# A change to a kernel

A Trainium2 kernel in Tile. Each change is traced through the code before it is run; then its result is given, and at the end why.

## The inputs

From the reference program:

~~~python
kernel_name = 'mk_xattn_seq_d1_seqx_r4_64a91f'
~~~

The reference program's inputs, by name, type and shape:

~~~text
x: float32 [16, 112, 320]
ctx_2048: float32 [16, 375, 512]
fside_S_0: float32 [112]
L0_xattn_W_q: float32 [320, 320]
L0_xattn_W_k: float32 [512, 320]
L0_xattn_W_v: float32 [512, 320]
L0_xattn_W_k_ip: float32 [512, 320]
L0_xattn_W_v_ip: float32 [512, 320]
L0_xattn_W_out: float32 [320, 320]
L0_xattn_b_out: float32 [320]
~~~

## The kernel

This version passes the check below.

~~~python
from contextlib import ExitStack
import concourse.bass as bass
import concourse.tile as tile
from concourse import mybir
from concourse.masks import make_identity
from concourse._compat import with_exitstack
F32 = mybir.dt.float32
F32R = mybir.dt.float32r
BF16 = mybir.dt.bfloat16
AF = mybir.ActivationFunctionType
ALU = mybir.AluOpType
AX = mybir.AxisListType
PSUM = bass.MemoryType.PSUM
S, C, E, H, DH = 112, 320, 512, 20, 16
TT, NI = 371, 4
TP = TT + 1
XW = NI + TP
EK = E // 128
CK = ((0, 128), (1, 128), (2, 64))
T0 = (0, 116, 244)
TN = (116, 128, 127)
TE = (116, 244, 372)
US = 264
UO = DH + NI
UW = 2 * US + UO + TE[2]
MC = 4
LEAD = 10
STEP = 980.0
EPS = 1e-12
DBG = True
@with_exitstack
def xattn_kernel(ctx: ExitStack, tc: tile.TileContext, x, xT, cT, ipT, ipN, fs,
                 wq, wk, wv, wki, wvi, wo, bo, sel, msk, out):
    nc = tc.nc
    NB = x.shape[0]
    NH = NB * H
    NTOK = ipN.shape[0]
    pe, act, dve, pool, sp = nc.tensor, nc.scalar, nc.vector, nc.gpsimd, nc.sync
    ctx.enter_context(tc.manual_schedule())
    cp = ctx.enter_context(tc.tile_pool(name="cp", bufs=1))
    p1 = ctx.enter_context(tc.tile_pool(name="p1", bufs=1))
    p2 = ctx.enter_context(tc.tile_pool(name="p2", bufs=2))
    p3 = ctx.enter_context(tc.tile_pool(name="p3", bufs=3))
    pn_pool = ctx.enter_context(tc.tile_pool(name="pn", bufs=LEAD + 2))
    psS = ctx.enter_context(tc.tile_pool(name="psS", bufs=2, space=PSUM))
    psT = ctx.enter_context(tc.tile_pool(name="psT", bufs=1, space=PSUM))
    psZ = ctx.enter_context(tc.tile_pool(name="psZ", bufs=2, space=PSUM))
    psM = ctx.enter_context(tc.tile_pool(name="psM", bufs=1, space=PSUM))
    psA = ctx.enter_context(tc.tile_pool(name="psA", bufs=2, space=PSUM))
    todo = {}
    now = [0]
    def at(delay, eng, fn):
        todo.setdefault((now[0] + delay, eng), []).append(fn)
    def run(eng):
        for fn in todo.pop((now[0], eng), []):
            fn()
    def run_all():
        while todo:
            for eng in "avp":
                run(eng)
            now[0] += 1
    class Chain:
        LAG = {"vv": 0, "va": 1, "vm": 2, "vp": 1, "av": 1, "am": 2, "aa": 0, "ma": 0, "mv": 0, "mm": 0,
               "pv": 2, "pp": 1, "pm": 1, "ap": 1, "mp": 1, "pa": 1}
        def __init__(self):
            self.ops, self.ready, self.last = [], 0, None
        def add(self, *ops):
            if not self.ops:
                self.last = None
            self.ops.extend(ops)
        def take(self, eng):
            if not self.ops or self.ops[0][0] != eng:
                return None
            if self.last and now[0] < self.last[1] + self.LAG[self.last[0] + eng]:
                return None
            op = self.ops.pop(0)
            op[1]()
            self.last = (eng, now[0])
            return op[2] if len(op) > 2 else 0
        def drain(self):
            while self.ops:
                self.ops.pop(0)[1]()
    mq, gq, dq = Chain(), Chain(), Chain()
    def trickle(n=1):
        for _ in range(n):
            for q in (mq, gq, dq):
                if q.take("v") is not None:
                    break
    def pA():
        return psA.tile([128, 512], F32, tag="A", name="pa")
    def pM():
        return psM.tile([128, 512], F32, tag="M", name="pm")
    def pcopy(dst, src):
        pool.tensor_scalar(dst, src, 1.0, 1.0, ALU.mult, ALU.mult)
    def slot(u):
        return u[:, 0:3 * US].rearrange("p (k w) -> p k w", w=US)[:, :, 0:DH]
    ident = cp.tile([128, 128], F32, name="ident")
    make_identity(nc, ident)
    identb = cp.tile([128, 128], BF16, name="identb")
    dve.tensor_copy(identb, ident)
    half = cp.tile([128, H], F32, name="half")
    dve.memset(half, 0.5)
    KS = [cp.tile([99, H, XW], BF16, name=f"KS{i}") for i in range(2)]
    QS = [cp.tile([99, H * S + 16], BF16, name=f"QS{i}") for i in range(2)]
    QV = [t[:, 0:H * S].rearrange("p (h s) -> p h s", s=S) for t in QS]
    PL = [cp.tile([128, 3, 128], BF16, name=f"PL{i}") for i in range(3)]
    U = [[cp.tile([128, 2, UW], F32R, name=f"U{i}{j}") for j in range(2)] for i in range(2)]
    Ub = [[cp.tile([128, UW], BF16, name=f"Ub{i}{j}") for j in range(2)] for i in range(2)]
    def fill_constants():
        for t in KS:
            pool.memset(t[96:99], 1.0)
        for t in QS:
            dve.memset(t[0:96, H * S:], 0.0)
        for t in PL:
            dve.memset(t[:, :, S:128], 0.0)
        for i in range(2):
            dve.memset(U[i][0][:, :, UO + TE[0]:US].bitcast(F32), 0.0)
            dve.memset(Ub[i][0][:, UO + TE[0]:US], 0.0)
    def load_split(w, nk, nm):
        rows = w.shape[0]
        raw = p2.tile([128, 4, C], F32, tag="V", name="wraw")
        full = rows // 128
        sp.dma_start(raw[:, 0:full, :], w[0:128 * full].rearrange("(k p) c -> p k c", p=128))
        if rows % 128:
            sp.dma_start(raw[0:rows % 128, full, :], w[128 * full:rows])
        hi = cp.tile([128, nk, C], F32R, name=nm + "h")
        lo = cp.tile([128, nk, C], F32R, name=nm + "l")
        for (p, k0, k1) in ((128, 0, full), (rows % 128, full, full + 1)):
            if p and k1 > k0:
                act.copy(hi[0:p, k0:k1], raw[0:p, k0:k1])
                dve.tensor_tensor(lo[0:p, k0:k1], raw[0:p, k0:k1], hi[0:p, k0:k1].bitcast(F32), ALU.subtract)
        return hi, lo
    fst = cp.tile([S, 1], F32, name="fst")
    bob = cp.tile([S, C], F32, name="bob")
    mskt = cp.tile([80, C], F32, name="mskt")
    iph = cp.tile([128, EK, NTOK], F32R, name="iph")
    ipl = cp.tile([128, EK, NTOK], F32R, name="ipl")
    kip = cp.tile([128, 3, 3, NTOK], BF16, name="kip")
    vip = cp.tile([NTOK, C], F32, name="vip")
    def image_tokens():
        ipTt = p1.tile([128, EK, NTOK], F32, tag="ah", name="ipTt")
        sp.dma_start(ipTt, ipT.rearrange("(k p) t -> p k t", p=128))
        ipNt = p1.tile([NTOK, E], F32, tag="qp", name="ipNt")
        sp.dma_start(ipNt, ipN)
        ss = cp.tile([NTOK, 1], F32, name="ss")
        ipj = p1.tile([NTOK, E], F32, tag="xl", name="ipj")
        dve.scalar_tensor_tensor(out=ipj, in0=ipNt, scalar=1.0, in1=ipNt, op0=ALU.mult, op1=ALU.mult, accum_out=ss)
        pool.tensor_tensor(ss, ss, half[0:NTOK, 0:1], ALU.pow)
        dve.tensor_scalar(ss, ss, EPS, None, ALU.max)
        dve.reciprocal(ss, ss)
        dve.tensor_scalar(ipj, ipNt, ss, None, ALU.mult)
        pt = pA()
        for k in range(EK):
            pe.transpose(pt[:, k * NTOK:(k + 1) * NTOK], ipj[:, k * 128:(k + 1) * 128], ident[0:NTOK, 0:NTOK])
        ptv = pt[:, 0:EK * NTOK].rearrange("p (k t) -> p k t", k=EK)
        act.copy(iph, ptv)
        dve.tensor_tensor(ipl, ptv, iph.bitcast(F32), ALU.subtract)
        wraw = p2.tile([128, 4, C], F32, tag="V", name="wraw")
        sp.dma_start(wraw, wki.rearrange("(k p) c -> p k c", p=128))
        for mt, m in CK:
            ps = pA()
            for k in range(EK):
                pe.matmul(ps[0:m, 0:NTOK], wraw[:, k, 128 * mt:128 * mt + m], ipTt[:, k], start=k == 0, stop=k == EK - 1)
            act.copy(kip[0:m, mt, 0], ps[0:m, 0:NTOK])
            r1 = p1.tile([128, NTOK], F32, tag="kr", name="kr")
            dve.tensor_tensor(r1[0:m], ps[0:m, 0:NTOK], kip[0:m, mt, 0], ALU.subtract)
            dve.tensor_copy(kip[0:m, mt, 1], r1[0:m])
            dve.tensor_tensor(kip[0:m, mt, 2], r1[0:m], kip[0:m, mt, 1], ALU.subtract)
        wraw = p2.tile([128, 4, C], F32, tag="V", name="wraw")
        sp.dma_start(wraw, wvi.rearrange("(k p) c -> p k c", p=128))
        ps = pA()
        for k in range(EK):
            pe.matmul(ps[0:NTOK, 0:C], ipTt[:, k], wraw[:, k], start=k == 0, stop=k == EK - 1)
        act.copy(vip, ps[0:NTOK, 0:C])
    V, QP, RAW, XR, XS = {}, {}, {}, {}, {}
    NM, LS, IPS, ZT, QQ, RL, N2 = {}, {}, {}, {}, {}, {}, {}
    PN, PF, PH, SP_, ZP, TPs = {}, {}, {}, {}, {}, {}
    ready = set()
    seen = {"T": -1, "Z": -1, "K": -1, "U": -1, "M": -1}
    def fetch_ctx(b):
        for k in range(EK):
            raw = p1.tile([128, TP], F32, tag="craw", name="craw", bufs=4)
            sp.dma_start(raw, cT[b, 128 * k:128 * k + 128])
            RAW[b, k] = raw
    def fetch_x(g):
        w = min(2, NB - 2 * g) * S
        raw = p1.tile([128, 3, 2 * S], F32, tag="xr", name="xr")
        sp.dma_start(raw[:, 0:2, 0:w], xT[0:256, 2 * g * S:2 * g * S + w].rearrange("(k p) t -> p k t", p=128))
        sp.dma_start(raw[0:64, 2, 0:w], xT[256:320, 2 * g * S:2 * g * S + w])
        XR[g] = raw
    def qsplit(g):
        w = min(2, NB - 2 * g) * S
        raw = XR.pop(g)
        xh = p1.tile([128, 3, 2 * S], F32R, tag="xh", name="xh")
        xl = p1.tile([128, 3, 2 * S], F32R, tag="xl", name="xl")
        XS[g] = xh, xl
        for k0, k1, p in ((0, 2, 128), (2, 3, 64)):
            at(0, "a", lambda k0=k0, k1=k1, p=p: act.copy(xh[0:p, k0:k1, 0:w], raw[0:p, k0:k1, 0:w]))
            at(0, "v", lambda k0=k0, k1=k1, p=p: dve.tensor_tensor(
                xl[0:p, k0:k1, 0:w], raw[0:p, k0:k1, 0:w], xh[0:p, k0:k1, 0:w].bitcast(F32), ALU.subtract))
        at(0, "p", lambda: ready.add(("x", g)))
    def qproj(g):
        w = min(2, NB - 2 * g) * S
        while ("x", g) not in ready:
            yield -1
        xh, xl = XS.pop(g)
        QP[g] = qp = p1.tile([128, 3, 3, 2 * S], BF16, tag="qp", name="qp")
        for mt, m in CK:
            ps = pA()
            n = 0
            for k, p in CK:
                for a, b in ((WQh, xh), (WQl, xh), (WQh, xl)):
                    pe.matmul(ps[0:m, 0:w], a[0:p, k, 128 * mt:128 * mt + m], b[0:p, k, 0:w], start=n == 0, stop=n == 8)
                    n += 1
                    yield 105
            def evac(mt=mt, m=m, ps=ps):
                r1 = p1.tile([128, 2 * S], F32, tag="qr", name="qr", bufs=2)
                q1, q2, q3 = (qp[0:m, mt, j, 0:w] for j in range(3))
                at(0, "a", lambda: act.activation(q1, ps[0:m, 0:w], AF.Copy, scale=0.25))
                at(0, "v", lambda: dve.scalar_tensor_tensor(out=r1[0:m, 0:w], in0=ps[0:m, 0:w], scalar=0.25, in1=q1,
                                                            op0=ALU.mult, op1=ALU.subtract))
                at(1, "a", lambda: act.copy(q2, r1[0:m, 0:w]))
                at(1, "p", lambda: pool.tensor_tensor(q3, r1[0:m, 0:w], q2, ALU.subtract))
            evac()
    def qstack(b):
        qp, c0 = QP[b // 2], (b % 2) * S
        assert seen["T"] >= H * (b - 1) - 1
        for mt, m in CK:
            for r, c in enumerate((0, 0, 1, 1, 0, 2)):
                sp.dma_start(out=QV[b % 2][16 * r:16 * r + 16, 8 * mt:8 * mt + m // 16], in_=qp[0:m, mt, c, c0:c0 + S])
    Xh = [p1.tile([128, XW], F32R, tag=f"Xh{k}", name=f"Xh{k}") for k in range(EK)]
    Xl = [p1.tile([128, XW], F32R, tag=f"Xl{k}", name=f"Xl{k}") for k in range(EK)]
    def split(b, k):
        raw = RAW.pop((b, k))
        e, n = ((pool, "p") if k % 2 else (dve, "v"))
        at(0, "a", lambda: act.copy(Xh[k][:, NI:XW], raw))
        at(0, "a", lambda: act.copy(Xh[k][:, 0:NI], iph[:, k, NI * b:NI * b + NI]))
        at(0, n, lambda: e.tensor_tensor(Xl[k][:, NI:XW], raw, Xh[k][:, NI:XW].bitcast(F32), ALU.subtract))
        at(0, "p", lambda: pcopy(Xl[k][:, 0:NI], ipl[:, k, NI * b:NI * b + NI].bitcast(F32)))
        at(0, "p", lambda: ready.add((b, k)))
        if k == EK - 1 and b + 1 < NB:
            at(2, "p", lambda: fetch_ctx(b + 1))
    def kvg(b):
        if b % 2 == 0:
            qsplit(b // 2)
        if b % 2 == 0:
            yield from qproj(b // 2)
            if 2 * (b // 2 + 1) < NB:
                at(2, "p", lambda: fetch_x(b // 2 + 1))
        for mt, m in CK:
            ps = pA()
            n = 0
            for k in range(EK):
                while (b, k) not in ready:
                    yield -1
                for a, x_ in ((WKh, Xh), (WKl, Xh), (WKh, Xl)):
                    pe.matmul(ps[0:m, 0:TP], a[:, k, 128 * mt:128 * mt + m], x_[k][:, NI:XW], start=n == 0, stop=n == 11)
                    n += 1
                    yield 158
            def evac(mt=mt, m=m, ps=ps):
                kp = p2.tile([128, 3, XW], BF16, tag="kp", name="kp")
                r1 = p1.tile([128, TP], F32, tag="kr1", name="kr1", bufs=2)
                k1, k2, k3 = (kp[0:m, j, NI:XW] for j in range(3))
                def stack(*rows):
                    assert seen["T"] >= H * (b - 1) - 1
                    for r, c in rows:
                        sp.dma_start(out=KS[b % 2][16 * r:16 * r + 16, 8 * mt:8 * mt + m // 16, :], in_=kp[0:m, c, :])
                at(0, "a", lambda: act.copy(k1, ps[0:m, 0:TP]))
                at(0, "v", lambda: dve.tensor_tensor(r1[0:m], ps[0:m, 0:TP], k1, ALU.subtract))
                at(0, "p", lambda: pcopy(kp[0:m, :, 0:NI], kip[0:m, mt, :, NI * b:NI * b + NI]))
                at(0, "p", lambda: stack((0, 0), (2, 0), (5, 0)))
                at(1, "a", lambda: act.copy(k2, r1[0:m]))
                at(1, "p", lambda: pool.tensor_tensor(k3, r1[0:m], k2, ALU.subtract))
                at(1, "p", lambda: stack((1, 1), (3, 1)))
                at(2, "p", lambda: stack((4, 2)))
                if mt == 2:
                    at(2, "p", lambda: (seen.update(K=b), DBG and print("K", b, "at step", now[0])))
                if mt == 0:
                    at(2, "p", lambda: qstack(b))
            while mt == 0 and seen["T"] < H * (b - 1) - 1:
                yield -1
            evac()
        while seen["Z"] < H * (b - 1) - 1:
            yield -1
        V[b] = Vt = p2.tile([128, 3, C], F32, tag="V", name="V")
        u, ub = U[b % 2][0], Ub[b % 2][0]
        for t in range(3):
            c0, w = NI + T0[t], NI + TE[t]
            ps = pA()
            n = 0
            for k in range(EK):
                for a, x_ in ((Xh, Xh), (Xh, Xl), (Xl, Xh)):
                    pe.matmul(ps[:, 0:w], a[k][:, c0:c0 + 128], x_[k][:, 0:w], start=n == 0, stop=n == 11)
                    n += 1
                    yield max(w / 2.4, 107)
            def evac(t=t, c0=c0, w=w, ps=ps):
                s0 = US * t + DH
                hi, lo = u[:, 0, s0:s0 + w], u[:, 1, s0:s0 + w]
                for (d0, d1, sc) in ((0, c0, 1.0), (c0, w, 0.5)):
                    at(0, "a", lambda d0=d0, d1=d1, sc=sc: act.activation(hi[:, d0:d1], ps[:, d0:d1], AF.Copy, scale=sc))
                    at(0, "v", lambda d0=d0, d1=d1, sc=sc: dve.scalar_tensor_tensor(
                        out=lo[:, d0:d1], in0=ps[:, d0:d1], scalar=sc, in1=hi[:, d0:d1].bitcast(F32),
                        op0=ALU.mult, op1=ALU.subtract))
                at(1, "p", lambda: pcopy(ub[:, s0:s0 + w], hi.bitcast(F32)))
            evac()
            ps = pA()
            n = 0
            for k in range(EK):
                for a, x_ in ((Xh, WVh), (Xh, WVl), (Xl, WVh)):
                    pe.matmul(ps[:, 0:C], a[k][:, c0:c0 + 128], x_[:, k], start=n == 0, stop=n == 11)
                    n += 1
                    if t == 2 and n % 3 == 0 and b + 1 < NB:
                        split(b + 1, k)
                    yield 135
            at(0, "a", lambda t=t, ps=ps: act.copy(Vt[:, t], ps[:, 0:C]))
        def last():
            slots_hi(H * b)
            slots_lo(H * b)
            pool.dma_start(out=U[b % 2][1], in_=u)
            sp.dma_start(out=Ub[b % 2][1], in_=ub)
            seen["U"] = b
            if DBG: print("U", b, "at step", now[0])
        at(1, "p", last)
    def scores_mm(i):
        b, h = divmod(i, H)
        SP_[i] = ps = psS.tile([128, 512], F32, tag="S", name="pss")
        pe.matmul(ps[:, 0:NI + TT], QS[b % 2][0:96, h * S:h * S + 128], KS[b % 2][0:96, h, 0:NI + TT],
                  start=True, stop=True)
    def scores_max(i):
        b, h = divmod(i, H)
        if h == 0:
            NM[b] = p3.tile([S, H], F32, tag="nm", name="nm")
            LS[b] = p3.tile([S, H], F32, tag="ls", name="ls")
        dve.tensor_reduce(NM[b][:, h:h + 1], SP_[i][0:S, NI:NI + TT], AX.X, ALU.max, negate=True)
        if h % MC == MC - 1:
            max_rows(i)
    def scores_ip(i):
        b, h = divmod(i, H)
        if h == 0:
            IPS[b] = p3.tile([S, H, NI], F32, tag="ips", name="ips")
        act.copy(IPS[b][:, h], SP_[i][0:S, 0:NI])
    def scores_exp(i):
        b, h = divmod(i, H)
        PN[i] = pn = pn_pool.tile([S, TP], F32, tag="pn", name="pn")
        act.activation(pn[:, 0:TT], SP_.pop(i)[0:S, NI:NI + TT], AF.Exp, bias=NM[b][:, h:h + 1],
                       accum_out=LS[b][:, h:h + 1])
    def max_rows(i):
        b, h = divmod(i, H)
        h0 = h - MC + 1
        nmv = NM[b][:, h0:h + 1]
        m3 = p2.tile([S, 3, MC], BF16, tag="m3", name="m3")
        r = p2.tile([S, MC], F32, tag="mr", name="mr")
        mT = p2.tile([3 * MC, S], BF16, tag="mT", name="mT")
        box = []
        def tr():
            box.append(psM.tile([128, 1024], BF16, tag="M", name="pm"))
            pe.transpose(box[0][0:3 * MC, 0:S], m3.rearrange("p a b -> p (a b)"), identb[0:S, 0:S])
        def ev():
            act.copy(mT, box[0][0:3 * MC, 0:S])
            sp.dma_start(out=QV[b % 2][96:99, h0:h + 1], in_=mT)
            seen["M"] = i
        mq.add(("v", lambda: dve.tensor_copy(m3[:, 0], nmv)),
               ("v", lambda: dve.tensor_tensor(r, nmv, m3[:, 0], ALU.subtract)),
               ("v", lambda: dve.tensor_copy(m3[:, 1], r)),
               ("v", lambda: dve.tensor_tensor(m3[:, 2], r, m3[:, 1], ALU.subtract)),
               ("m", tr, 100), ("a", ev))
    def probs_mm(i):
        b, h = divmod(i, H)
        assert seen["M"] >= i
        seen["T"] = i
        TPs[i] = pt = psT.tile([128, 512], F32, tag="T", name="pt")
        for k in range(3):
            pe.matmul(pt[:, k * S:(k + 1) * S], KS[b % 2][0:99, h, NI + T0[k]:NI + T0[k] + 128],
                      QV[b % 2][0:99, h], start=True, stop=True)
    def probs_exp(i):
        PF[i] = pf = p2.tile([128, 3, S], F32, tag="pf", name="pf")
        act.activation(pf, TPs.pop(i)[:, 0:3 * S].rearrange("p (k s) -> p k s", k=3), AF.Exp)
    def probs_hi(i):
        ph = p2.tile([128, 3, S], F32R, tag="ph", name="ph", bufs=3)
        dve.tensor_copy(ph, PF[i])
        PH[i] = (ph, PL[i % 3])
    def probs_lo(i):
        ph, pl = PH[i]
        pool.tensor_tensor(pl[:, :, 0:S], PF.pop(i), ph.bitcast(F32), ALU.subtract)
    def slots_hi(i):
        b, h = divmod(i, H)
        u, ub = U[b % 2][i % 2], Ub[b % 2][i % 2]
        vs = V[b][:, :, DH * h:DH * h + DH]
        act.copy(slot(u[:, 0]), vs)
        act.copy(slot(ub), vs)
    def slots_lo(i):
        b, h = divmod(i, H)
        u = U[b % 2][i % 2]
        vs = V[b][:, :, DH * h:DH * h + DH]
        pool.tensor_tensor(slot(u[:, 1]), vs, slot(u[:, 0]).bitcast(F32), ALU.subtract)
    PLAN = (("l", 2), ("h0", 2), ("h0", 0), ("l", 1), ("h1", 2), ("h0", 1), ("h1", 1), ("h1", 0), ("l", 0))
    def mix_mm(i):
        b, h = divmod(i, H)
        ph, pl = PH.pop(i)
        seen["Z"] = i
        u, ub = U[b % 2][i % 2], Ub[b % 2][i % 2]
        ZP[i] = z = psZ.tile([128, 512], F32, tag="Z", name="pz")
        for n, (kind, k) in enumerate(PLAN):
            w, kk, c0 = UO + TE[k], TN[k], US * k
            st, sto = n == 0, n == len(PLAN) - 1
            if kind == "l":
                pe.matmul(z[:, 0:w], pl[0:kk, k], ub[0:kk, c0:c0 + w], start=st, stop=sto)
            else:
                pe.matmul(z[0:S, 0:w], ph[0:kk, k], u[0:kk, int(kind[1]), c0:c0 + w], start=st, stop=sto)
    def mix_out(i):
        b, h = divmod(i, H)
        if h == 0:
            QQ[b] = p2.tile([S, H], F32, tag="qq", name="qq")
        z = ZP.pop(i)
        jk = p1.tile([S, TT], BF16, tag="jk", name="jk")
        dve.scalar_tensor_tensor(out=jk, in0=z[0:S, UO:UO + TT], scalar=1.0, in1=PN.pop(i)[:, 0:TT],
                                 op0=ALU.mult, op1=ALU.mult, accum_out=QQ[b][:, h:h + 1])
        if h % 5 == 4:
            norm(b, h - 4)
    def mix_text(i):
        b, h = divmod(i, H)
        if h == 0:
            ZT[b] = p2.tile([S, H, UO], F32, tag="zt", name="zt")
        act.copy(ZT[b][:, h], ZP[i][0:S, 0:UO])
    def norm(b, h0):
        if h0 == 0:
            RL[b] = p2.tile([S, H], F32, tag="rl", name="rl")
            N2[b] = p2.tile([S, H], F32, tag="n2", name="n2")
        hs = slice(h0, h0 + 5)
        rl, n2, ls, qq = RL[b][:, hs], N2[b][:, hs], LS[b][:, hs], QQ[b][:, hs]
        gq.add(("v", lambda: dve.reciprocal(rl, ls)),
               ("v", lambda: dve.scalar_tensor_tensor(out=n2, in0=qq, scalar=2.0, in1=rl, op0=ALU.mult, op1=ALU.mult)),
               ("v", lambda: dve.tensor_tensor(n2, n2, rl, ALU.mult)),
               ("v", lambda: dve.tensor_scalar(n2, n2, 0.0, None, ALU.max)),
               ("p", lambda: pool.tensor_tensor(n2, n2, half[0:S, 0:5], ALU.pow)))
    def finish(b):
        zt, ips, rl, n2 = ZT.pop(b), IPS.pop(b), RL.pop(b), N2.pop(b)
        fu = p2.tile([S, H, NI], F32, tag="fu", name="fu")
        m4 = p2.tile([S, H], F32, tag="m4", name="m4")
        xt = p1.tile([S, C], F32, tag="xt", name="xt")
        at_ = p1.tile([S, H, DH], F32, tag="at", name="at")
        atf = at_.rearrange("p h d -> p (h d)")
        selt = p1.tile([NTOK, 80], F32, tag="selt", name="selt")
        vbd = p1.tile([80, C], F32, tag="vbd", name="vbd")
        pipT = p1.tile([80, S], F32, tag="pipT", name="pipT")
        ah = p1.tile([128, 3, S], F32R, tag="ah", name="ah")
        al = p1.tile([128, 3, S], F32R, tag="al", name="al")
        ps = {}
        def bc(t, n):
            return t.unsqueeze(2).to_broadcast((S, H, n))
        def start():
            sp.dma_start(selt, sel[:, 80 * b:80 * b + 80])
            sp.dma_start(xt, x[b])
            dve.tensor_tensor(at_, zt[:, :, 0:DH], bc(rl, DH), ALU.mult)
        def vmm():
            ps["v"] = pM()
            pe.matmul(ps["v"][0:80, 0:C], selt, vip, start=True, stop=True)
        def tr1():
            ps["t"] = pM()
            pe.transpose(ps["t"][0:80, 0:S], fu.rearrange("p h n -> p (h n)"), ident[0:S, 0:S])
        def imm():
            ps["i"] = pM()
            pe.matmul(ps["i"][0:S, 0:C], pipT, vbd, start=True, stop=True)
        def tr2():
            ps["a"] = pM()
            for k, p in CK:
                pe.transpose(ps["a"][0:p, k * S:(k + 1) * S], atf[:, 128 * k:128 * k + p], ident[0:S, 0:S])
        def src(k0, k1, p):
            return ps["a"][0:p, k0 * S:k1 * S].rearrange("p (k s) -> p k s", s=S)
        def ahi():
            act.copy(ah[:, 0:2], src(0, 2, 128))
            act.copy(ah[0:64, 2:3], src(2, 3, 64))
        def alo(k0, k1, p):
            dve.tensor_tensor(al[0:p, k0:k1], src(k0, k1, p), ah[0:p, k0:k1].bitcast(F32), ALU.subtract)
        def omm():
            ps["o"] = pM()
            n = 0
            for a, w in ((ah, WOh), (ah, WOl), (al, WOh)):
                for k, p in CK:
                    pe.matmul(ps["o"][0:S, 0:C], a[0:p, k], w[0:p, k], start=n == 0, stop=n == 8)
                    n += 1
        def end():
            dve.tensor_tensor(xt, ps["o"][0:S, 0:C], xt, ALU.add)
            sp.dma_start(out[b], xt)
        tt, ts = dve.tensor_tensor, dve.tensor_scalar
        dq.add(
            ("v", start),
            ("p", lambda: pool.tensor_tensor(xt, xt, bob, ALU.add)),
            ("m", vmm, 540),
            ("v", lambda: tt(vbd, ps["v"][0:80, 0:C], mskt, ALU.mult)),
            ("v", lambda: ts(n2, n2, EPS, None, ALU.max)),
            ("v", lambda: dve.reciprocal(n2, n2)),
            ("v", lambda: dve.scalar_tensor_tensor(out=n2, in0=n2, scalar=0.5, in1=rl, op0=ALU.mult, op1=ALU.mult)),
            ("v", lambda: tt(fu, zt[:, :, DH:UO], bc(n2, NI), ALU.mult)),
            ("v", lambda: tt(fu, fu, ips, ALU.add)),
            ("v", lambda: dve.tensor_reduce(m4, fu, AX.X, ALU.max)),
            ("v", lambda: tt(fu, fu, bc(m4, NI), ALU.subtract)),
            ("a", lambda: act.activation(fu, fu, AF.Exp)),
            ("v", lambda: dve.tensor_reduce(m4, fu, AX.X, ALU.add)),
            ("v", lambda: dve.reciprocal(m4, m4)),
            ("v", lambda: ts(m4, m4, fst, None, ALU.mult)),
            ("v", lambda: tt(fu, fu, bc(m4, NI), ALU.mult)),
            ("m", tr1, 110),
            ("a", lambda: act.copy(pipT, ps["t"][0:80, 0:S])),
            ("m", imm, 540),
            ("v", lambda: tt(atf, ps["i"][0:S, 0:C], atf, ALU.add)),
            ("m", tr2, 340),
            ("a", ahi),
            ("v", lambda: alo(0, 2, 128)),
            ("v", lambda: alo(2, 3, 64)),
            ("m", omm, 1200),
            ("v", end),
        )
    fetch_ctx(0)
    WKh, WKl = load_split(wk, 4, "wk")
    fetch_x(0)
    WQh, WQl = load_split(wq, 3, "wq")
    fill_constants()
    sp.dma_start(fst, fs)
    sp.dma_start(bob, bo.to_broadcast((S, C)))
    sp.dma_start(mskt, msk)
    image_tokens()
    WVh, WVl = load_split(wv, 4, "wv")
    WOh, WOl = load_split(wo, 3, "wo")
    for k in range(EK):
        split(0, k)
    run_all()
    for _ in kvg(0):
        run_all()
    run_all()
    def prep_all():
        for b in range(1, NB):
            yield from kvg(b)
    a_gen = prep_all()
    for j in range(min(LEAD, NH)):
        scores_mm(j)
        scores_ip(j)
        scores_max(j)
        scores_exp(j)
        if j >= MC:
            mq.drain()
    for j in range(2):
        probs_mm(j)
        probs_exp(j)
        probs_hi(j)
        probs_lo(j)
    def force(what, b):
        if seen[what] < b:
            print("late", what, b)
            while seen[what] < b:
                if next(a_gen, -1) < 0:
                    for key in sorted(todo, key=lambda k: (k[0], "avp".index(k[1]))):
                        for fn in todo.pop(key):
                            fn()
    credit = 0.0
    base = now[0]
    for i in range(NH + LEAD):
        now[0] = base + i
        if i >= NH and not dq.ops:
            break
        b, h = divmod(i, H)
        if i < NH:
            if h == 0:
                force("U", b)
            credit += STEP
            c = dq.take("m")
            if c is not None:
                credit -= c
            while credit > 0:
                c = next(a_gen, -1)
                if c < 0:
                    credit = min(credit, 0.0)
                    break
                credit -= c
            mix_mm(i)
            if i + 2 < NH:
                probs_mm(i + 2)
            if i + LEAD < NH:
                force("K", (i + LEAD) // H)
                scores_mm(i + LEAD)
            mq.take("m")
        else:
            dq.take("m")
        if 0 < i and i + LEAD - 1 < NH:
            scores_exp(i + LEAD - 1)
        mq.take("a")
        if h + 1 < H and i < NH:
            slots_hi(i + 1)
        run("a")
        if i < NH:
            mix_text(i)
        if i + 2 < NH:
            probs_exp(i + 2)
        if i + LEAD < NH:
            scores_ip(i + LEAD)
        dq.take("a")
        trickle()
        run("v")
        trickle()
        if i < NH:
            mix_out(i)
        trickle()
        if i + 2 < NH:
            probs_hi(i + 2)
        trickle()
        if i + LEAD < NH:
            scores_max(i + LEAD)
        trickle()
        if h + 1 < H and i < NH:
            slots_lo(i + 1)
        if i + 2 < NH:
            probs_lo(i + 2)
        run("p")
        gq.take("p") is None and dq.take("p")
        if i < NH and h == H - 1:
            assert not dq.ops, len(dq.ops)
            gq.drain()
            finish(b)
    dq.drain()
def _layout(inputs):
    import numpy as np
    x = np.asarray(inputs["x"])
    ctx_ = np.asarray(inputs["ctx_2048"])
    NB = x.shape[0]
    g = lambda n: np.asarray(inputs["L0_xattn_" + n])
    text = ctx_[:, 0:TT]
    ip = ctx_[:, TT:].reshape(NB * NI, E)
    cT = np.concatenate([text, text[:, 0:TP - TT]], axis=1).transpose(0, 2, 1)
    perm = []
    for m0, nh in ((0, 8), (8, 8), (16, 4)):
        perm += [(m0 + j) * DH + d for d in range(DH) for j in range(nh)]
    perm = np.array(perm)
    sel = np.zeros((NB * NI, NB * 80), np.float32)
    for b in range(NB):
        for h in range(H):
            for n in range(NI):
                sel[NI * b + n, 80 * b + NI * h + n] = 1.0
    msk = np.zeros((80, C), np.float32)
    for h in range(H):
        msk[NI * h:NI * h + NI, DH * h:DH * h + DH] = 1.0
    arrays = {
        "x": x, "xT": x.reshape(NB * S, C).T, "cT": cT, "ipT": ip.T, "ipN": ip,
        "fs": np.asarray(inputs["fside_S_0"]).reshape(S, 1),
        "wq": g("W_q")[:, perm], "wk": g("W_k")[:, perm], "wv": g("W_v"),
        "wki": g("W_k_ip")[:, perm], "wvi": g("W_v_ip"), "wo": g("W_out"),
        "bo": g("b_out").reshape(1, C), "sel": sel, "msk": msk,
    }
    return {k: np.ascontiguousarray(v) for k, v in arrays.items()}
def kernel(**inputs):
    import concourse.bacc as _bacc
    from concourse.bass_utils import run_bass_kernel_spmd as _run
    nc = _bacc.Bacc("TRN2", target_bir_lowering=False, num_devices=1)
    arrays = _layout(inputs)
    args = [nc.dram_tensor(f"in_{n}", a.shape, mybir.dt.from_np(a.dtype), kind="ExternalInput").ap()
            for n, a in arrays.items()]
    out = nc.dram_tensor("out_0", arrays["x"].shape, F32, kind="ExternalOutput").ap()
    with tile.TileContext(nc) as tc:
        xattn_kernel(tc, *args, out)
    r = _run(nc, [{f"in_{n}": a for n, a in arrays.items()}], core_ids=[0])
    return r.results[0]["out_0"]
~~~

## The check

Each version is built for the chip and then run in the instruction-level simulator with its race detector on. The run must end, and the outputs must be finite and agree with the reference within bounds. A version can fail by a data race, a semaphore race, a deadlock, NaN or inf, wrong values, a read of memory that it has not written, or a refusal by the build. The simulator fills memory that was never written with NaN and refuses most reads of bytes that still belong to an earlier tile. Tile gives a tile its slot at its first write; tiles of one tag take their slots in the order in which the code first writes them, while other ready work may be reordered; a deadlock over slots is found when the kernel is built.

## Change 1, to the kernel above

~~~diff
--- before.py
+++ after.py
@@ -54,10 +54,15 @@
     def run(eng):
         for fn in todo.pop((now[0], eng), []):
             fn()
+    moves = []
+    def restack(n=3):
+        for _ in range(min(n, len(moves))):
+            moves.pop(0)()
     def run_all():
         while todo:
             for eng in "avp":
                 run(eng)
+            restack(99)
             now[0] += 1
     class Chain:
         LAG = {"vv": 0, "va": 1, "vm": 2, "vp": 1, "av": 1, "am": 2, "aa": 0, "ma": 0, "mv": 0, "mm": 0,
@@ -199,6 +204,9 @@
             at(0, "v", lambda k0=k0, k1=k1, p=p: dve.tensor_tensor(
                 xl[0:p, k0:k1, 0:w], raw[0:p, k0:k1, 0:w], xh[0:p, k0:k1, 0:w].bitcast(F32), ALU.subtract))
         at(0, "p", lambda: ready.add(("x", g)))
+    open_ = [0, 0]
+    def close(j=0):
+        open_[j] -= 1
     def qproj(g):
         w = min(2, NB - 2 * g) * S
         while ("x", g) not in ready:
@@ -206,6 +214,9 @@
         xh, xl = XS.pop(g)
         QP[g] = qp = p1.tile([128, 3, 3, 2 * S], BF16, tag="qp", name="qp")
         for mt, m in CK:
+            while open_[0] > 1:
+                yield -1
+            open_[0] += 1
             ps = pA()
             n = 0
             for k, p in CK:
@@ -219,15 +230,21 @@
                 at(0, "a", lambda: act.activation(q1, ps[0:m, 0:w], AF.Copy, scale=0.25))
                 at(0, "v", lambda: dve.scalar_tensor_tensor(out=r1[0:m, 0:w], in0=ps[0:m, 0:w], scalar=0.25, in1=q1,
                                                             op0=ALU.mult, op1=ALU.subtract))
+                at(0, "v", close)
                 at(1, "a", lambda: act.copy(q2, r1[0:m, 0:w]))
                 at(1, "p", lambda: pool.tensor_tensor(q3, r1[0:m, 0:w], q2, ALU.subtract))
+                at(1, "p", lambda: close(1))
+            while open_[1] > 1:
+                yield -1
+            open_[1] += 1
             evac()
     def qstack(b):
         qp, c0 = QP[b // 2], (b % 2) * S
         assert seen["T"] >= H * (b - 1) - 1
         for mt, m in CK:
             for r, c in enumerate((0, 0, 1, 1, 0, 2)):
-                sp.dma_start(out=QV[b % 2][16 * r:16 * r + 16, 8 * mt:8 * mt + m // 16], in_=qp[0:m, mt, c, c0:c0 + S])
+                moves.append(lambda mt=mt, m=m, r=r, c=c: sp.dma_start(
+                    out=QV[b % 2][16 * r:16 * r + 16, 8 * mt:8 * mt + m // 16], in_=qp[0:m, mt, c, c0:c0 + S]))
     Xh = [p1.tile([128, XW], F32R, tag=f"Xh{k}", name=f"Xh{k}") for k in range(EK)]
     Xl = [p1.tile([128, XW], F32R, tag=f"Xl{k}", name=f"Xl{k}") for k in range(EK)]
     def split(b, k):
@@ -241,13 +258,20 @@
         if k == EK - 1 and b + 1 < NB:
             at(2, "p", lambda: fetch_ctx(b + 1))
     def kvg(b):
-        if b % 2 == 0:
-            qsplit(b // 2)
-        if b % 2 == 0:
-            yield from qproj(b // 2)
-            if 2 * (b // 2 + 1) < NB:
-                at(2, "p", lambda: fetch_x(b // 2 + 1))
+        if b == 0:
+            qsplit(0)
+            yield from qproj(0)
+            at(3, "p", lambda: qstack(0))
+            if NB > 2:
+                at(2, "p", lambda: fetch_x(1))
+        while seen["T"] < H * (b - 1) - 1:
+            yield -1
+        if b > 0:
+            qstack(b)
         for mt, m in CK:
+            while open_[0] > 1:
+                yield -1
+            open_[0] += 1
             ps = pA()
             n = 0
             for k in range(EK):
@@ -264,9 +288,11 @@
                 def stack(*rows):
                     assert seen["T"] >= H * (b - 1) - 1
                     for r, c in rows:
-                        sp.dma_start(out=KS[b % 2][16 * r:16 * r + 16, 8 * mt:8 * mt + m // 16, :], in_=kp[0:m, c, :])
+                        moves.append(lambda r=r, c=c: sp.dma_start(
+                            out=KS[b % 2][16 * r:16 * r + 16, 8 * mt:8 * mt + m // 16, :], in_=kp[0:m, c, :]))
                 at(0, "a", lambda: act.copy(k1, ps[0:m, 0:TP]))
                 at(0, "v", lambda: dve.tensor_tensor(r1[0:m], ps[0:m, 0:TP], k1, ALU.subtract))
+                at(0, "v", close)
                 at(0, "p", lambda: pcopy(kp[0:m, :, 0:NI], kip[0:m, mt, :, NI * b:NI * b + NI]))
                 at(0, "p", lambda: stack((0, 0), (2, 0), (5, 0)))
                 at(1, "a", lambda: act.copy(k2, r1[0:m]))
@@ -274,18 +300,23 @@
                 at(1, "p", lambda: stack((1, 1), (3, 1)))
                 at(2, "p", lambda: stack((4, 2)))
                 if mt == 2:
-                    at(2, "p", lambda: (seen.update(K=b), DBG and print("K", b, "at step", now[0])))
-                if mt == 0:
-                    at(2, "p", lambda: qstack(b))
-            while mt == 0 and seen["T"] < H * (b - 1) - 1:
-                yield -1
+                    at(2, "p", lambda: moves.append(lambda: (seen.update(K=b), DBG and print("K", b, "at step", now[0]))))
             evac()
         while seen["Z"] < H * (b - 1) - 1:
             yield -1
         V[b] = Vt = p2.tile([128, 3, C], F32, tag="V", name="V")
         u, ub = U[b % 2][0], Ub[b % 2][0]
         for t in range(3):
+            if t == 1 and b % 2 and b + 1 < NB:
+                qsplit((b + 1) // 2)
+            if t == 2 and b % 2 and b + 1 < NB:
+                yield from qproj((b + 1) // 2)
+                if b + 3 < NB:
+                    at(2, "p", lambda: fetch_x((b + 3) // 2))
             c0, w = NI + T0[t], NI + TE[t]
+            while open_[0] > 1:
+                yield -1
+            open_[0] += 1
             ps = pA()
             n = 0
             for k in range(EK):
@@ -301,8 +332,12 @@
                     at(0, "v", lambda d0=d0, d1=d1, sc=sc: dve.scalar_tensor_tensor(
                         out=lo[:, d0:d1], in0=ps[:, d0:d1], scalar=sc, in1=hi[:, d0:d1].bitcast(F32),
                         op0=ALU.mult, op1=ALU.subtract))
+                at(0, "v", close)
                 at(1, "p", lambda: pcopy(ub[:, s0:s0 + w], hi.bitcast(F32)))
             evac()
+            while open_[0] > 1:
+                yield -1
+            open_[0] += 1
             ps = pA()
             n = 0
             for k in range(EK):
@@ -313,6 +348,7 @@
                         split(b + 1, k)
                     yield 135
             at(0, "a", lambda t=t, ps=ps: act.copy(Vt[:, t], ps[:, 0:C]))
+            at(0, "a", close)
         def last():
             slots_hi(H * b)
             slots_lo(H * b)
@@ -552,6 +588,7 @@
                     for key in sorted(todo, key=lambda k: (k[0], "avp".index(k[1]))):
                         for fn in todo.pop(key):
                             fn()
+                    restack(99)
     credit = 0.0
     base = now[0]
     for i in range(NH + LEAD):
@@ -581,12 +618,12 @@
             mq.take("m")
         else:
             dq.take("m")
-        if 0 < i and i + LEAD - 1 < NH:
-            scores_exp(i + LEAD - 1)
         mq.take("a")
         if h + 1 < H and i < NH:
             slots_hi(i + 1)
         run("a")
+        if 0 < i and i + LEAD - 1 < NH:
+            scores_exp(i + LEAD - 1)
         if i < NH:
             mix_text(i)
         if i + 2 < NH:
@@ -611,6 +648,7 @@
         if i + 2 < NH:
             probs_lo(i + 2)
         run("p")
+        restack()
         gq.take("p") is None and dq.take("p")
         if i < NH and h == H - 1:
             assert not dq.ops, len(dq.ops)
~~~

### Trace

1. The diff, hunk by hunk:
- `moves` and `restack`: a FIFO of deferred DMAs, emptied in `run_all`.
- `open_`/`close`: counters around `pA()` tiles (tag `A`, 2 banks) and `qr` (2 slots).
- `qproj`: gated by those counters.
- `qstack`: its 18 DMAs into `QS` go through `moves`.
- `kvg`: projects Q for the next pair inside odd batches (t=1, t=2), waits on `seen["T"]` first, and defers `KS` stacking from `kp` (2 slots). The K marker is deferred too.
- V half: PSUM gates.
- `force`: `restack(99)`.
- Main loop: `scores_exp` moves behind `run("a")`, and `restack()` follows `run("p")`.

2. Is every bank of tag `A` evacuated in the code before its reuse? Each gate is `while open_[0] > 1: yield -1`, then +1, so at most two are open. K and Q close after the DVE read on list `v`. U closes after its two `lo` ops. V closes after `act.copy(Vt...)`. A third first write therefore follows the traced readers of the first tile. For `qr`, `close(1)` follows the Pool subtraction. PSUM and `qr` close here.

3. Can a gate yield -1 forever? In `kvg(0)` each yield is followed by `run_all`, which runs every close. In the main loop `run("a")`, `run("v")` and `run("p")` run the closes due. In `force`, a -1 empties `todo` in time order, then `moves`. No endless loop is found.

4. First batch. `at(3, "p", lambda: qstack(0))` is registered after the last `evac`, whose q3 write is at delay 1. `run_all` reaches delay 3 later, pushes 18 moves, and `restack(99)` issues them in the same pass. `QP[0]` is fully written. K stacks follow the same way, so K=0 is marked before `scores_mm(0)`.

5. `kvg(1)` starts at step 0, since T is 1 and the gate needs -1. `qstack(1)` pushes 18 moves, and `restack()` issues 3 per step, so they leave in steps 0 to 5. With 980 credit and 158 per matmul, the yields per step are 7, 6, 6, 6, 7. The evacuations of mt=0, 1, 2 fall in steps 1, 3 and 5. The mt=0 moves are numbers 19 to 24, and they issue in steps 6 and 7.

6. Question: `kp` has two slots, so does mt=2 need the slot of mt=0 too early? Its first write, `act.copy(k1, ...)`, is in step 5, while the last readers of mt=0 are on the SP queue in steps 6 and 7. ACT must therefore wait for DMAs written later in the code. Is that a cycle? Those DMAs need k1, k2 and k3 of mt=0 and its `pcopy` (steps 1 and 2). Ahead of them on SP stand Q moves whose data are ready. The other SP entry that needs ACT is the `mT` DMA in `ev`. `max_rows` is added at steps with i mod 4 = 1, and its transpose and `ev` come three steps later, at 4, 8, 12. None is in 5 to 7. ACT stalls, SP proceeds, the slot is freed: a delay, not a cycle.

7. Same question for b=2. `force("K", 1)` at step 10 finds K still 0, because 37 moves need 13 steps. It runs the generator until two banks are open, empties `todo`, then issues all moves, including the K marker. Next, `qproj(1)` runs in steps 11 to 14, V of t=2 ends in step 17, and the gate T >= 19 opens at step 18. Q moves leave in steps 18 to 23. `vmm` takes 540 in step 22, so mt=2 evacuates in step 24. The mt=0 moves leave in steps 24 and 25. The `mT` copy of step 24 is taken by `mq.take("a")`, before `run("a")`, so it is ahead of the blocked copy on ACT. The next is step 28. No cycle.

8. Batch 3: its gate T >= 39 opens at step 38, the same phase modulo 4 and the same `finish` work. Batch 2 has about 8666 of matmul credit left after step 24, against about 10000 available before 38, so the start is again at 38. Later odd batches carry 2835 more, which may shift the next start by a step or two. A start three steps later would put an `mT` DMA between the blocked copy and its moves; the printed budget does not lead there.

9. Does `QP`, one slot, get overwritten early? `QP[1]` is first written at step 12, and the reads of `QP[0]` by `qstack(1)` left by step 5. `QP[1]` then serves b=2 and b=3, and the next projection is in t=2 of batch 3, after those moves. `xr` is refetched after `qproj`, and `qsplit` for the next pair runs one t earlier; the wait on `("x", g)` closes it.

10. Could scores read a stale `KS` or `QS`? The marker is pushed after the last K row and `moves` is FIFO, so K=b means all 36 DMAs are in the code. `force("K", ...)` stands before `scores_mm`, so Tile orders the reads after completion. The WAR side is closed by the T gate at the top of `kvg`: the old batch's last `probs_mm` is already written. Lambdas bind `mt`, `m`, `r`, `c`; `b`, `kp` and `qp` are per call.

11. `scores_exp(i+9)` behind `run("a")`: `psS` holds tiles i+9 and i+10, and i+8 was popped the step before. `NM` comes from the previous step. The evacuations now ahead need matmuls written earlier in the step. No cycle.

12. Weighing: operands, dtypes and spaces are unchanged, and all accesses are tracked by Tile. The riskiest is the late read of `kp` against two slots. It is closed because SP has nothing that waits on the stalled ACT copy in those steps. If the build insisted on whole-program order over slots, the outcome would be a deadlock there. The forecast is a pass.

Verdict before the run: it passes the check (chance of passing: 66 in 100).

### Result

The version passed the check.

## Why change 1 passed

A near version deadlocked:

~~~text
DeadlockException: Deadlock detected!
Tile qr_1298 (needed by I-1328, InstTensorScalarPtr from kernel.py::231) is waiting for a slot of tag 'qr' (without tag= or offset=, a tile's tag is its name) of pool 'p1' (bufs=2); all of that tag's slots are held by qr_1237, qr_1248.
Tile pa_1391 (needed by I-1392, InstMatmult from kernel.py::341) is waiting for a slot of tag 'A' of pool 'psA' (bufs=2); all of that tag's slots are held by pa_1288, pa_1299.
If the tiles on a line above must be live at the same time, raise bufs= for their tag or give some of them another tag.
  line 691, in kernel: with tile.TileContext(nc) as tc:
~~~

From that version to this one:

~~~diff
--- before.py
+++ after.py
@@ -205,7 +205,7 @@
                 xl[0:p, k0:k1, 0:w], raw[0:p, k0:k1, 0:w], xh[0:p, k0:k1, 0:w].bitcast(F32), ALU.subtract))
         at(0, "p", lambda: ready.add(("x", g)))
-    open_ = [0]
-    def close():
-        open_[0] -= 1
+    open_ = [0, 0]
+    def close(j=0):
+        open_[j] -= 1
     def qproj(g):
         w = min(2, NB - 2 * g) * S
@@ -234,4 +234,8 @@
                 at(1, "a", lambda: act.copy(q2, r1[0:m, 0:w]))
                 at(1, "p", lambda: pool.tensor_tensor(q3, r1[0:m, 0:w], q2, ALU.subtract))
+                at(1, "p", lambda: close(1))
+            while open_[1] > 1:
+                yield -1
+            open_[1] += 1
             evac()
     def qstack(b):
~~~

The weakest place is tag `qr`: two slots for three evacuations in `qproj`. In the near version `close` fired after the DVE read of the bank, one step before q2 and q3 read `r1`, so the bank gate did not bound `qr`.

Credit puts the evacuations of mt=0 and mt=1 of `qproj(1)` both in step 12, and mt=2 in step 13. The ids agree: `qr_1248` comes eleven after `qr_1237`, which one bank tile, nine matmuls and the second `r1` tile fill exactly, so nothing of another step lies between. In step 13 `run("v")` writes the third `r1` (I-1328) before `run("p")` writes q3 of mt=0.

The message shows the waits; the cycle is likely this. I-1328 needs q3 to free a slot. On Pool q3 stands behind `probs_lo`. That needs `probs_hi`, which stands on DVE behind I-1328. `pa_1288`, the bank I-1328 must read, then stays held, and with `pa_1299` it blocks `pa_1391`.

`while open_[1] > 1: yield -1` with `at(1, "p", lambda: close(1))` delays the third evacuation to step 14, after the q3 writes of step 13. The rule comes from the message and the code: the release of a slot must not stand, in queue order, behind work that needs the blocked first write. The kernel above had no such gate and passed, but there `qproj` ran at the start of an even batch and no bank gate held it back.

On a chip. No chip run of this version is shown, and a pass in the simulator leaves that open.

The trace in hindsight. The forecast was right. Step 2 decided it, in one sentence: "For `qr`, `close(1)` follows the Pool subtraction." It never asked what happens without that gate, and step 12 ranks `kp` first, so the Pool and DVE leg through `probs_lo` and `probs_hi` went unseen. Recounted: yields 7, 6, 6, 6, 7; 37 moves in 13 steps; `mT` at steps 4, 8, 12; 8666 left after step 24. Step 8 rested on a guess about later odd batches; the pass settles that no cycle over `kp` arises for the batches of this test.

To carry over. When evacuations are spread over steps, count each tag's slots on its own: a gate that opens at the PSUM read does not bound a scratch tile read a step later. Check whether the slot's last reader stands on its queue behind work that needs the engine that would stall.
